# A change to a kernel

A Trainium2 kernel in raw Bass. Each change is traced through the code before it is run; then its result is given, and at the end why.

## The inputs

The reference program's inputs, by name, type and shape:

~~~text
L0_attn_a_hidden_states: float32 [2, 1024, 512]
L0_attn_a_Wq: float32 [512, 512]
L0_attn_a_Wc: float32 [512, 64]
L0_attn_a_Wk: float32 [64, 512]
L0_attn_a_Wv: float32 [64, 512]
L0_attn_a_Wo: float32 [512, 512]
L0_attn_b_w_attn: float32 [512, 1536]
L0_attn_b_b_attn: float32 [1536]
L0_attn_b_w_proj: float32 [512, 512]
L0_attn_b_b_proj: float32 [512]
L0_ffn_lora_A: float32 [8, 16, 512]
L0_ffn_lora_B: float32 [8, 512, 16]
L0_ffn_W: float32 [512, 512]
L0_ffn_bias: float32 [512]
L0_ffn_lora_weights: float32 [8]
~~~

## The kernel

This version passes the check below. Parts that the changes do not touch are left out, as marked.

~~~python
from contextlib import ExitStack
import numpy as np
import concourse.bass as bass
from concourse import mybir
ALU = mybir.AluOpType
ACT = mybir.ActivationFunctionType
AX = mybir.AxisListType
BF16 = mybir.dt.bfloat16
F32 = mybir.dt.float32
P = 128
B, S, D = 2, 1024, 512
H, DH = 32, 16
LATENT = 64
RANKS = 128
T = B * S
TILES = T // P
CHUNK = 512
NC = T // CHUNK
TPC = CHUNK // P
KC = D // P
GH = 4
GPB = H // GH
NG = B * GPB
GD = GH * DH
VW = 32
EPS = 1e-5
LORA_SCALE = 2.0
NEG = -1e30
LOWEST = -3e38
BANKS = 8
Q_PARTS = (0, 0, 0, 1, 1, 2)
K_PARTS = (0, 1, 2, 0, 1, 0)
SROWS = DH * len(Q_PARTS)
LEAD = 2
SLOTS = 3
PEELED_FRONT = 1
LOOPED = 12
def wait_past(e, sem, value):
    if not isinstance(value, int) or value > 0:
        e.wait_ge(sem, value)
def attention(nc, tag, causal, scale, consts, q_d, k_d, v_d, o_d, z_d, alibi_d):
    units = [(qh, kt) for qh in range(2) for kt in range((4 * (qh + 1)) if causal else 8)]
    NU = len(units)
    pieces = []
    for h in range(GH):
        for qt in range(8):
            for half in range(2):
                n = min(CHUNK, P * (qt + 1) - CHUNK * half) if causal else CHUNK
                if n > 0:
                    pieces.append((h, qt, half, n))
    NPC = len(pieces)
    PPU = NPC // NU
    al = 3 if causal else 0
    crow = SROWS + al
    rows = crow + 3
    TPU = 2
    NT = NU * TPU
    NP = 4
    MXB = 3
    LOAD = 16 * 2 * len(Q_PARTS) + (16 if causal else 0)
    SETS = SLOTS * (2 if causal else 1) + 1
    STORES = 16 * (GH + 1)
    SHIFT = 16 * 3 * 4
    first_of = {qh: min(u for u in range(NU) if units[u][0] == qh) for qh in range(2)}
    last_of = {qh: max(u for u in range(NU) if units[u][0] == qh) for qh in range(2)}
    LINKS = 5
    with ExitStack() as ctx:
        def sb(name, shape, dt):
            return ctx.enter_context(nc.sbuf_tensor(f"{tag}_{name}", shape, dt))
        def sem(name):
            return ctx.enter_context(nc.semaphore(f"{tag}_{name}"))
        q_sb = [sb(f"q{j}", [rows, GH * S], BF16) for j in range(SLOTS)]
        k_sb = [sb(f"k{j}", [rows, GH * S], BF16) for j in range(SLOTS)]
        v_sb = [sb(f"v{j}", [P, 8, GH * VW], F32) for j in range(SLOTS)]
        p_sb = sb("p", [P, NP, 2, CHUNK], F32)
        o_sb = sb("o", [P, 2, CHUNK], F32)
        mxp = sb("mxp", [P, GH * 8, 2], F32)
        negm = sb("negm", [P, GH * 8], F32)
        rest = sb("rest", [P, GH * 8], F32)
        cparts = sb("cparts", [P, 3, GH * 8], BF16)
        cturned = sb("cturned", [P, 3, GH * 8], BF16)
        ps_s = ctx.enter_context(nc.psum_tensor(f"{tag}_ps_s", [P, 4, CHUNK], F32))
        ps_m = ctx.enter_context(nc.psum_tensor(f"{tag}_ps_m", [P, MXB, CHUNK], F32))
        ps_o = ctx.enter_context(nc.psum_tensor(f"{tag}_ps_o", [P, CHUNK], F32))
        rows_set = sem("rows_set")
        qk_loaded = [sem(f"qk_loaded{j}") for j in range(SLOTS)]
        v_loaded = [sem(f"v_loaded{j}") for j in range(SLOTS)]
        piece_ready = sem("piece_ready")
        piece_taken = sem("piece_taken")
        chain = sem("chain")
        shift_ready = sem("shift_ready")
        shift_loaded = sem("shift_loaded")
        score_ready = sem("score_ready")
        exp_done = sem("exp_done")
        pv_done = sem("pv_done")
        out_copied = sem("out_copied")
        out_stored = [sem(f"out_stored{qh}") for qh in range(2)]
        block = ctx.enter_context(nc.Block())
        @block.sync
        def _(sp):
            def load(g, j):
                for r, part in enumerate(Q_PARTS):
                    sp.dma_start(
                        q_sb[j][DH * r:DH * (r + 1), :].rearrange("d (h t) -> d h t", h=GH),
                        q_d[part, bass.ds(g * GD, GD), :].rearrange("(h d) t -> d h t", d=DH),
                    ).then_inc(qk_loaded[j], 16)
                for r, part in enumerate(K_PARTS):
                    sp.dma_start(
                        k_sb[j][DH * r:DH * (r + 1), :].rearrange("d (h t) -> d h t", h=GH),
                        k_d[part, bass.ds(g * GD, GD), :].rearrange("(h d) t -> d h t", d=DH),
                    ).then_inc(qk_loaded[j], 16)
                if causal:
                    sp.dma_start(k_sb[j][SROWS:crow, :], alibi_d[bass.ds(g * al, al), :]).then_inc(qk_loaded[j], 16)
                sp.dma_start(v_sb[j][:, :, :], v_d[bass.ds(g * P, P), :].rearrange("p (k c) -> p k c", k=8)
                             ).then_inc(v_loaded[j], 16)
            def shift_rows(g, j):
                sp.wait_ge(shift_ready, g + 1)
                for w in range(3):
                    row = q_sb[j][crow + w:crow + w + 1, :].rearrange("w (n i c) -> w n i c", n=GH * 8, i=4)
                    for i in range(4):
                        sp.dma_start(row[:, :, i, :], cturned[32 * i:32 * (i + 1), w, :]).then_inc(shift_loaded, 16)
            def store(s, qh):
                sp.wait_ge(out_copied, 2 * s + qh + 1)
                half = slice(qh * CHUNK, (qh + 1) * CHUNK)
                for h in range(GH):
                    sp.dma_start(o_d[bass.ds(s * GD + h * DH, DH), half],
                                 o_sb[VW * h:VW * h + DH, qh, :]).then_inc(out_stored[qh], 16)
                sp.dma_start(z_d[qh, bass.ds(s * GH, GH), :], o_sb[DH:P:VW, qh, :]).then_inc(out_stored[qh], 16)
            def step(s, j, ahead=True, loads=True):
                store(s, 0)
                if ahead:
                    shift_rows(s + 1, (j + 1) % SLOTS)
                store(s, 1)
                if loads:
                    sp.wait_ge(pv_done, NU * (s + 1))
                    load(s + SLOTS, j)
            if causal:
                sp.wait_ge(rows_set, SETS)
            for g in range(SLOTS):
                load(g, g)
            shift_rows(0, 0)
            step(0, 0)
            with sp.Fori(0, LOOPED // SLOTS) as turn:
                for n in range(SLOTS):
                    step(turn * SLOTS + (n + PEELED_FRONT), (n + PEELED_FRONT) % SLOTS)
            for s in range(PEELED_FRONT + LOOPED, NG):
                step(s, s % SLOTS, ahead=s + 1 < NG, loads=s + SLOTS < NG)
            for qh in range(2):
                sp.wait_ge(out_stored[qh], STORES * NG)
        @block.tensor
        def _(pe):
            def loads(turn, n):
                return n // SLOTS + 1 if turn is None else turn + (n // SLOTS + 1)
            def maxima(g, j, lo, hi, turn, n):
                for i in range(lo, hi):
                    h, qt, half, keys = pieces[i]
                    bank = (NPC * j + i) % MXB
                    if i == 0:
                        pe.wait_ge(qk_loaded[j], loads(turn, n) * LOAD)
                    wait_past(pe, piece_taken, g * NPC + (i - MXB + 1))
                    q = q_sb[j][0:crow, h * S + qt * P:h * S + (qt + 1) * P]
                    k = k_sb[j][0:crow, h * S + half * CHUNK:h * S + half * CHUNK + keys]
                    diagonal = causal and half == qt // 4
                    if diagonal:
                        pe.matmul(ps_m[:, bank, keys - P:keys], consts["ident_bf"][:, :],
                                  consts["mask_qk"][:, :], start=True, stop=False, skip_group_check=True)
                    pe.matmul(ps_m[:, bank, 0:keys], q, k, start=not diagonal, stop=True,
                              skip_group_check=diagonal).then_inc(piece_ready, 1)
            def scores(s, j, u, pair):
                qh, kt = units[u]
                off = max(0, P * kt - CHUNK * qh) if causal else 0
                diagonal = causal and P * kt >= CHUNK * qh
                if u == 0 and pair == 0:
                    pe.wait_ge(shift_loaded, s * SHIFT + SHIFT)
                wait_past(pe, exp_done, s * NT + (2 * u + pair - 1))
                for h in (2 * pair, 2 * pair + 1):
                    k = k_sb[j][0:rows, h * S + kt * P:h * S + (kt + 1) * P]
                    q = q_sb[j][0:rows, h * S + qh * CHUNK + off:h * S + (qh + 1) * CHUNK]
                    if diagonal:
                        pe.matmul(ps_s[:, h, off:off + P], consts["ident_bf"][:, :],
                                  consts["mask_kq"][:, :], start=True, stop=False, skip_group_check=True)
                    mm = pe.matmul(ps_s[:, h, off:CHUNK], k, q, start=not diagonal, stop=True,
                                   skip_group_check=diagonal)
                mm.then_inc(score_ready, 1)
            def values(s, j, u, turn, n):
                qh, kt = units[u]
                off = max(0, P * kt - CHUNK * qh) if causal else 0
                pe.wait_ge(exp_done, s * NT + (2 * u + 2))
                if u == 0:
                    pe.wait_ge(v_loaded[j], loads(turn, n) * 16)
                if u == first_of[qh]:
                    wait_past(pe, out_copied, 2 * s + qh)
                for h in range(GH):
                    mm = pe.matmul(ps_o[VW * h:VW * (h + 1), off:CHUNK], v_sb[j][:, kt, VW * h:VW * (h + 1)],
                                   p_sb[:, (2 * u + h // 2) % NP, h % 2, off:CHUNK],
                                   start=(u == first_of[qh]), stop=(u == last_of[qh]))
                mm.then_inc(pv_done, 1)
            def step(s, j, turn=None, n=0):
                for u in range(NU):
                    past, share = (u + LEAD) // NU + 1, (u + LEAD) % NU * PPU
                    def ahead(lo, hi):
                        if turn is not None or s + past < NG:
                            maxima(s + past, (j + past) % SLOTS, share + lo, share + hi, turn, n + past)
                    scores(s, j, u, 0)
                    ahead(0, PPU // 4)
                    scores(s, j, u, 1)
                    ahead(PPU // 4, PPU // 2)
                    if u:
                        values(s, j, u - 1, turn, n)
                    ahead(PPU // 2, PPU)
                values(s, j, NU - 1, turn, n)
            pe.wait_ge(rows_set, SETS)
            maxima(0, 0, 0, NPC, None, 0)
            maxima(1, 1, 0, PPU * LEAD, None, 1)
            step(0, 0)
            with pe.Fori(0, LOOPED // SLOTS) as turn:
                for n in range(PEELED_FRONT, PEELED_FRONT + SLOTS):
                    step(turn * SLOTS + n, n % SLOTS, turn, n)
            for s in range(PEELED_FRONT + LOOPED, NG):
                step(s, s % SLOTS, None, s)
        @block.scalar
        def _(act):
            def copy_out(s, qh):
                act.wait_ge(pv_done, s * NU + (last_of[qh] + 1))
                wait_past(act, out_stored[qh], s * STORES)
                act.activation(o_sb[:, qh, :], ps_o[:, :], ACT.Copy).then_inc(out_copied, 1)
            def step(s):
                for u, (qh, kt) in enumerate(units):
                    off = max(0, P * kt - CHUNK * qh) if causal else 0
                    wait_past(act, pv_done, s * NU + (u - 1))
                    for pair in range(2):
                        act.wait_ge(score_ready, s * NT + (2 * u + pair + 1))
                        act.activation(p_sb[:, (2 * u + pair) % NP, :, off:CHUNK],
                                       ps_s[:, 2 * pair:2 * pair + 2, off:CHUNK], ACT.Exp,
                                       scale=scale).then_inc(exp_done, 1)
                    if u == last_of[0] + 1:
                        copy_out(s, 0)
                copy_out(s, 1)
            step(0)
            with act.Fori(0, LOOPED) as turn:
                step(turn + PEELED_FRONT)
            for s in range(PEELED_FRONT + LOOPED, NG):
                step(s)
        @block.vector
        def _(dve):
            def reduce_piece(g, j, i):
                h, qt, half, keys = pieces[i]
                dve.wait_ge(piece_ready, g * NPC + (i + 1))
                dve.tensor_reduce(mxp[:, 8 * h + qt, half:half + 1], ps_m[:, (NPC * j + i) % MXB, 0:keys],
                                  AX.X, ALU.max).then_inc(piece_taken, 1)
            def shift(g):
                def link(ins, n):
                    ins.then_inc(chain, 1)
                    dve.wait_ge(chain, g * LINKS + (n + 1))
                dve.wait_ge(piece_taken, g * NPC + NPC)
                wait_past(dve, shift_ready, g)
                link(dve.tensor_reduce(negm[:, :], mxp[:, :, :], AX.X, ALU.max, negate=True), 0)
                link(dve.tensor_copy(cparts[:, 0, :], negm[:, :]), 1)
                link(dve.tensor_tensor(rest[:, :], negm[:, :], cparts[:, 0, :], ALU.subtract), 2)
                link(dve.tensor_copy(cparts[:, 1, :], rest[:, :]), 3)
                link(dve.tensor_tensor(cparts[:, 2, :], rest[:, :], cparts[:, 1, :], ALU.subtract), 4)
                wait_past(dve, shift_loaded, g * SHIFT)
                dve.transpose(cturned[:, :, :], cparts[:, :, :]).then_inc(shift_ready, 1)
            def step(s, j, ahead=True, beyond=True):
                if ahead:
                    for i in range(PPU * LEAD, NPC):
                        reduce_piece(s + 1, (j + 1) % SLOTS, i)
                    shift(s + 1)
                if beyond:
                    for i in range(PPU * LEAD):
                        reduce_piece(s + 2, (j + 2) % SLOTS, i)
            for j in range(SLOTS):
                dve.memset(k_sb[j][SROWS:rows, :], 1.0).then_inc(rows_set, 1)
                if causal:
                    dve.memset(q_sb[j][SROWS:rows, :], 1.0).then_inc(rows_set, 1)
            dve.memset(mxp[:, :, :], LOWEST).then_inc(rows_set, 1)
            dve.wait_ge(rows_set, SETS)
            for i in range(NPC):
                reduce_piece(0, 0, i)
            shift(0)
            for i in range(PPU * LEAD):
                reduce_piece(1, 1, i)
            step(0, 0)
            with dve.Fori(0, LOOPED // SLOTS) as turn:
                for n in range(SLOTS):
                    step(turn * SLOTS + (n + PEELED_FRONT), (n + PEELED_FRONT) % SLOTS)
            for s in range(PEELED_FRONT + LOOPED, NG):
                step(s, s % SLOTS, ahead=s + 1 < NG, beyond=s + 2 < NG)
def bank_plan(tasks):
    return {task: (n % BANKS, n // BANKS) for n, task in enumerate(tasks)}
class Banks:
    def __init__(self, nc, ctx, tag, tasks):
        self.place = bank_plan(tasks)
        assert len(self.place) == len(tasks)
        self.ps = ctx.enter_context(nc.psum_tensor(f"{tag}_ps", [P, BANKS, CHUNK], F32))
        self.full = [ctx.enter_context(nc.semaphore(f"{tag}_full{b}")) for b in range(BANKS)]
        self.drained = [ctx.enter_context(nc.semaphore(f"{tag}_drained{b}")) for b in range(BANKS)]
    def out(self, task):
        return self.ps[:, self.place[task][0], :]
    def wait_empty(self, pe, task):
        bank, before = self.place[task]
        if before:
            pe.wait_ge(self.drained[bank], before)
    def wait_full(self, e, task):
        bank, before = self.place[task]
        e.wait_ge(self.full[bank], before + 1)
    def wait_drained(self, e, task):
        bank, before = self.place[task]
        e.wait_ge(self.drained[bank], before + 1)
    def fill(self, task):
        return self.full[self.place[task][0]]
    def drain(self, task):
        return self.drained[self.place[task][0]]
class Norm:
    def __init__(self, nc, ctx, tag, x_sb, consts):
        def sb(name, shape):
            return ctx.enter_context(nc.sbuf_tensor(f"{tag}_{name}", shape, F32))
        def sem(name):
            return ctx.enter_context(nc.semaphore(f"{tag}_{name}"))
        self.x_sb, self.minus_half = x_sb, consts["minus_half"]
        self.stats = sb("stats", [P, TPC, 6])
        self.mv = sb("mv", [P, TPC, 2])
# ... lines 323 to 330 left out
    def vector(self, dve, nth, c):
# ... lines 332 to 337 left out
        dve.wait_ge(self.steps, base + 2 * TPC)
        dve.tensor_scalar(self.var[:, :], self.mv[:, :, 1], EPS, None, ALU.add).then_inc(self.var_ready, 1)
        dve.wait_ge(self.rstd_ready, nth + 1)
        for t in range(TPC):
            dve.tensor_scalar(self.xn[:, nth % 2, t, :], self.x_sb[:, c * TPC + t, :], self.mv[:, t, 0:1],
                              self.rstd[:, t:t + 1], ALU.subtract, ALU.mult).then_inc(self.xn_ready, 1)
    def gpsimd(self, pool, nth):
        pool.wait_ge(self.var_ready, nth + 1)
        pool.tensor_tensor(self.rstd[:, :], self.var[:, :], self.minus_half[:, 0:TPC],
                           ALU.pow).then_inc(self.rstd_ready, 1)
    def transposes(self, pe, banks, nth, tasks, ident):
        for kc, task in enumerate(tasks):
            banks.wait_empty(pe, task)
            for t in range(TPC):
                if kc == 0:
                    pe.wait_ge(self.xn_ready, nth * TPC + t + 1)
                mm = pe.transpose(banks.out(task)[:, t * P:(t + 1) * P],
                                  self.xn[:, nth % 2, t, kc * P:(kc + 1) * P], ident[:, :])
            mm.then_inc(banks.fill(task), 1)
def project_a(nc, env):
    x_sb, w, consts = env["x_sb"], env["w"], env["consts"]
    order = ["loraB"] + [("fold", kc) for kc in range(KC)]
    turn_tasks = {c: [("turn", c, kc) for kc in range(KC)] for c in range(NC)}
    order += turn_tasks[0]
    for c in range(NC):
        order += [("q", c, m) for m in range(KC)] + [("latent", c)]
        order += turn_tasks[c + 1] if c + 1 < NC else []
        order += [("rotated", c, m) for m in range(KC)]
        order += [("k", c, m) for m in range(KC)]
        order += [("v", c, t) for t in range(TPC)]
        order += [("rotated", c, KC + m) for m in range(KC)]
    MIX, PARTS = 3, 4
    PT = 2 * KC
    def plain_task(c, i):
        return ("q", c, i) if i < KC else ("k", c, i - KC)
    with ExitStack() as ctx:
        def sb(name, shape, dt=F32):
            return ctx.enter_context(nc.sbuf_tensor(f"pa_{name}", shape, dt))
        def sem(name):
            return ctx.enter_context(nc.semaphore(f"pa_{name}"))
        banks = Banks(nc, ctx, "pa", order)
        norm = Norm(nc, ctx, "pa", x_sb, consts)
        w_raw = w["proj"]
        lora_a = sb("lora_a", [RANKS, D])
# ... lines 382 to 392 left out
        roped = sb("roped", [P, MIX, CHUNK])
        rest = sb("rest", [P, MIX, CHUNK])
        parts = sb("parts", [P, PARTS, 3, CHUNK], BF16)
        vt = sb("vt", [P, 2, H, VW])
# ... lines 397 to 413 left out
        def _(sp):
# ... lines 415 to 442 left out
            for c in range(NC):
                b, half = c // 2, c % 2
                def store_v():
                    for t in range(TPC):
                        n = c * TPC + t
                        banks.wait_drained(sp, ("v", c, t))
                        sp.dma_start(
                            env["va_d"].rearrange("(g p) (k c) -> p g k c", p=P, k=8)[
                                :, b * GPB:(b + 1) * GPB, half * TPC + t, :],
                            vt[:, n % 2, :, :].rearrange("p (g h) c -> p g (h c)", h=GH)).then_inc(v_stored[n % 2], 16)
                for i in range(PT):
                    n = c * PT + i
                    sp.wait_ge(low_ready, n + 1)
                    dst = env["qa_d"] if i < KC else env["ka_d"]
                    row = b * D + (i % KC) * P
                    sp.dma_start(dst[:, row:row + P, half * CHUNK:(half + 1) * CHUNK].rearrange("w d t -> d w t"),
                                 parts[:, n % PARTS, :, :]).then_inc(parts_stored[n % PARTS], 16)
                    if i == 1:
                        store_v()
                    if c == 0 and i == 0:
                        banks.wait_full(sp, ("fold", KC - 1))
                        for dst, src in late:
                            sp.dma_start(dst, src).then_inc(late_loaded, 16)
                        sp.dma_start(w["bqk"][:, :], env["b_attn"][0:2 * D].rearrange("(m p) -> p m", p=P),
                                     allow_slow_non_contiguous=True).then_inc(late_loaded, 16)
            for i in range(PARTS):
                sp.wait_ge(parts_stored[i], 16 * (NC * PT // PARTS))
# ... lines 470 to 473 left out
        def _(pe):
            ident = consts["ident"]
            pe.wait_ge(lora_loaded, 16 * (KC + 2))
            for ot in range(KC):
                mm = pe.transpose(banks.out("loraB")[:, ot * P:(ot + 1) * P], lora_b[:, ot, :], ident[:, :])
            mm.then_inc(banks.fill("loraB"), 1)
            banks.wait_drained(pe, "loraB")
            pe.wait_ge(w_loaded, 16)
            for kc in range(KC):
                out = banks.out(("fold", kc))
                for ot in range(KC):
                    pe.matmul(out[:, ot * P:(ot + 1) * P], w_raw[:, ot, kc * P:(kc + 1) * P], ident[:, :],
                              start=(ot == 0), stop=False, skip_group_check=True)
                mm = pe.matmul(out, lora_a[:, kc * P:(kc + 1) * P], lora_bt[:, :], start=False, stop=True,
                               skip_group_check=True)
                mm.then_inc(banks.fill(("fold", kc)), 1)
            norm.transposes(pe, banks, 0, turn_tasks[0], ident)
            pe.wait_ge(attn_loaded, 64)
            pe.wait_ge(table_loaded, 48)
            for c in range(NC):
                def rotated(i):
                    task = ("rotated", c, i)
                    banks.wait_empty(pe, task)
                    banks.wait_drained(pe, plain_task(c, i))
                    pe.matmul(banks.out(task), rot[:, :], plain[:, i, :],
                              start=True, stop=True).then_inc(banks.fill(task), 1)
                for task in turn_tasks[c]:
                    banks.wait_drained(pe, task)
                for m in range(KC):
                    task = ("q", c, m)
                    banks.wait_empty(pe, task)
                    for kc in range(KC):
                        mm = pe.matmul(banks.out(task), w["q"][:, kc, m * P:(m + 1) * P], xnt[:, c % 2, kc, :],
                                       start=(kc == 0), stop=(kc == KC - 1))
                    mm.then_inc(banks.fill(task), 1)
                task = ("latent", c)
                banks.wait_empty(pe, task)
                for kc in range(KC):
                    mm = pe.matmul(banks.out(task)[0:LATENT, :], w["c"][:, kc, :], xnt[:, c % 2, kc, :],
                                   start=(kc == 0), stop=(kc == KC - 1))
                mm.then_inc(banks.fill(task), 1)
                if c + 1 < NC:
                    norm.transposes(pe, banks, c + 1, turn_tasks[c + 1], ident)
                for m in range(KC):
                    rotated(m)
                banks.wait_drained(pe, ("latent", c))
                for m in range(KC):
                    task = ("k", c, m)
                    banks.wait_empty(pe, task)
                    pe.matmul(banks.out(task), w["k"][:, m * P:(m + 1) * P], latent[:, c % 2, :],
                              start=True, stop=True).then_inc(banks.fill(task), 1)
                for t in range(TPC):
                    task = ("v", c, t)
                    banks.wait_empty(pe, task)
                    pe.matmul(banks.out(task), latent[:, c % 2, t * P:(t + 1) * P], w["v"][:, :],
                              start=True, stop=True).then_inc(banks.fill(task), 1)
                for m in range(KC):
                    rotated(KC + m)
        @block.scalar
        def _(act):
            def copy(dst, task):
                banks.wait_full(act, task)
                act.activation(dst, banks.out(task), ACT.Copy).then_inc(banks.drain(task), 1)
            def copy_plain(c, i):
                if c:
                    act.wait_ge(roped_ready, (c - 1) * PT + i + 1)
                copy(plain[:, i, :], plain_task(c, i))
            def high(c, i):
                n = c * PT + i
                if n >= PARTS:
                    act.wait_ge(parts_stored[n % PARTS], 16 * (n // PARTS))
                act.wait_ge(roped_ready, n + 1)
                act.activation(parts[:, n % PARTS, 0, :], roped[:, n % MIX, :], ACT.Copy).then_inc(high_ready, 1)
            def middle(c, i):
                n = c * PT + i
                act.wait_ge(rest_ready, n + 1)
                act.activation(parts[:, n % PARTS, 1, :], rest[:, n % MIX, :], ACT.Copy).then_inc(middle_ready, 1)
            def turned(c):
                for kc, task in enumerate(turn_tasks[c]):
                    copy(xnt[:, c % 2, kc, :], task)
            for kc in range(KC):
                copy(w["eff"][:, kc, :], ("fold", kc))
            turned(0)
            act.wait_ge(ones_set, 1)
            for c in range(NC):
                for i in range(KC):
                    copy_plain(c, i)
                banks.wait_full(act, ("latent", c))
                act.activation(latent[:, c % 2, :], banks.out(("latent", c))[0:LATENT, :],
                               ACT.Copy).then_inc(banks.drain(("latent", c)), 1)
                if c + 1 < NC:
                    turned(c + 1)
                for i in range(KC):
                    high(c, i)
                    if i:
                        middle(c, i - 1)
                    copy_plain(c, KC + i)
                for t in range(TPC):
                    n = c * TPC + t
                    if n >= 2:
                        act.wait_ge(v_stored[n % 2], 16 * (n // 2))
                    task = ("v", c, t)
                    banks.wait_full(act, task)
                    act.activation(vt[:, n % 2, :, 0:DH], banks.out(task).rearrange("p (h d) -> p h d", d=DH),
                                   ACT.Copy).then_inc(banks.drain(task), 1)
                for i in range(KC, PT):
                    high(c, i)
                    middle(c, i - 1)
                middle(c, PT - 1)
        @block.gpsimd
        def _(pool):
            pool.memset(vt[:, :, :, :], 1.0).then_inc(ones_set, 1)
            def times_cos(c, i):
                n = c * PT + i
                if n >= MIX:
                    pool.wait_ge(roped_ready, n - MIX + 1)
                if n == 0:
                    pool.wait_ge(table_loaded, 48)
                banks.wait_drained(pool, plain_task(c, i))
                at = (c % 2) * CHUNK
                pool.tensor_tensor(by_cos[:, n % MIX, :], plain[:, i, :], cos[:, at:at + CHUNK],
                                   ALU.mult).then_inc(cos_ready, 1)
            norm.gpsimd(pool, 0)
            norm.gpsimd(pool, 1)
            for c in range(NC):
                for i in range(KC):
                    times_cos(c, i)
                if c + 2 < NC:
                    norm.gpsimd(pool, c + 2)
                for i in range(KC, PT):
                    times_cos(c, i)
        @block.vector
        def _(dve):
            def rope(c, i):
                n = c * PT + i
                task = ("rotated", c, i)
                at = (c % 2) * CHUNK
                banks.wait_full(dve, task)
                if n == 0:
                    dve.wait_ge(table_loaded, 48)
                if n:
                    dve.wait_ge(roped_ready, n)
                dve.tensor_tensor(by_sin[:, :], banks.out(task), sin[:, at:at + CHUNK],
                                  ALU.mult).then_inc(banks.drain(task), 1)
                banks.wait_drained(dve, task)
                dve.wait_ge(cos_ready, n + 1)
                dve.tensor_tensor(roped[:, n % MIX, :], by_cos[:, n % MIX, :], by_sin[:, :],
                                  ALU.add).then_inc(roped_ready, 1)
            def less_high(n):
                dve.wait_ge(high_ready, n + 1)
                dve.tensor_tensor(rest[:, n % MIX, :], roped[:, n % MIX, :], parts[:, n % PARTS, 0, :],
                                  ALU.subtract).then_inc(rest_ready, 1)
            def low(n):
                dve.wait_ge(middle_ready, n + 1)
                dve.tensor_tensor(parts[:, n % PARTS, 2, :], rest[:, n % MIX, :], parts[:, n % PARTS, 1, :],
                                  ALU.subtract).then_inc(low_ready, 1)
            def normalise(c):
                dve.wait_ge(x_loaded[c], 16)
                norm.vector(dve, c, c)
            normalise(0)
            dve.wait_ge(lora_loaded, 16 * (KC + 2))
            banks.wait_full(dve, "loraB")
            dve.tensor_scalar(lora_bt[:, :], banks.out("loraB"), coef[:, 0:1], LORA_SCALE,
                              ALU.mult, ALU.mult).then_inc(banks.drain("loraB"), 1)
            normalise(1)
            for c in range(NC):
                for i in range(PT):
                    n = c * PT + i
                    if i == KC and c + 2 < NC:
                        banks.wait_full(dve, turn_tasks[c][-1])
                        normalise(c + 2)
                    rope(c, i)
                    if i >= 1:
                        less_high(n - 1)
                    if i >= 2:
                        low(n - 2)
                less_high(c * PT + PT - 1)
                low(c * PT + PT - 2)
                low(c * PT + PT - 1)
def output_and_ffn(nc, env, tag, o_d, z_d, rz_d, w_out, out_bias, nxt):
    x_sb, w, consts = env["x_sb"], env["w"], env["consts"]
    STEPS = NC + (2 if nxt else 1)
    MIX, PARTS, PT = 3, 4, 2 * KC
# ... lines 657 to 659 left out
    for k in range(STEPS):
        if k < NC:
            order += [("o", k, t) for t in range(TPC)]
        if 0 <= k - 1 < NC:
            order += f_turns[k - 1] + [("f", k - 1, t) for t in range(TPC)]
        if nxt and 0 <= k - 2 < NC:
            order += q_turns[k - 2] + [("qk", k - 2, m) for m in range(PT)] + [("v", k - 2, t) for t in range(TPC)]
    with ExitStack() as ctx:
        def sb(name, shape, dt=F32):
            return ctx.enter_context(nc.sbuf_tensor(f"{tag}_{name}", shape, dt))
        def sem(name):
            return ctx.enter_context(nc.semaphore(f"{tag}_{name}"))
        banks = Banks(nc, ctx, tag, order)
        f_norm = Norm(nc, ctx, tag + "_f", x_sb, consts)
        z_sb = sb("z", [P, NC, P])
        rz_sb = sb("rz", [P, NC, P])
# ... lines 676 to 685 left out
        if nxt:
            q_norm = Norm(nc, ctx, tag + "_q", x_sb, consts)
            q_xnt = sb("q_xnt", [P, 2, KC, CHUNK])
            rest = sb("rest", [P, MIX, CHUNK])
            parts = sb("parts", [P, PARTS, 3, CHUNK], BF16)
            vt = sb("vt", [P, 2, H, VW])
# ... lines 692 to 696 left out
            v_stored = [sem(f"v_stored{i}") for i in range(2)]
        added_per_chunk = TPC * (2 if out_bias is not None else 1)
        o_added, f_added, n = {}, {}, 0
        for k in range(STEPS):
            if k < NC and out_bias is not None:
                n += TPC
                o_added[k] = n
# ... lines 704 to 708 left out
        def _(sp):
            def chunk_of(t, c):
                return t[c % 2, (c // 2) * H:(c // 2 + 1) * H, :].rearrange("h (a t) -> (h a) t", t=P)
            def load_output(c):
                b, half = c // 2, c % 2
                sp.dma_start(o_sb[:, c % 2, :, :],
                             o_d[b * D:(b + 1) * D, half * CHUNK:(half + 1) * CHUNK].rearrange("(k p) t -> p k t", p=P)
                             ).then_inc(o_loaded[c % 2], 16)
                sp.wait_ge(rz_stored, 16 * NC)
                if c:
                    sp.wait_ge(o_scaled, KC * c)
                for kc in range(KC):
                    heads = rz_d[half, b * H + kc * (P // DH):b * H + (kc + 1) * (P // DH), :]
                    sp.dma_start(rzt[:, kc, :],
                                 heads.unsqueeze(1).broadcast_to([P // DH, DH, CHUNK])
                                 ).then_inc(o_loaded[c % 2], 16)
            for c in range(NC):
                sp.dma_start(z_sb[:, c, :], chunk_of(z_d, c)).then_inc(z_loaded, 16)
            for c in range(NC):
                sp.wait_ge(rz_ready, c + 1)
                sp.dma_start(chunk_of(rz_d, c), rz_sb[:, c, :]).then_inc(rz_stored, 16)
            for c in range(2):
                load_output(c)
            for k in range(STEPS):
                if k + 2 < NC:
                    banks.wait_full(sp, ("o", k, TPC - 1))
                    load_output(k + 2)
                c = k - 1
                if not nxt and 0 <= c < NC:
                    for t in range(TPC):
                        sp.wait_ge(added, f_added[c] - TPC + t + 1)
                        row = (c * TPC + t) * P
                        sp.dma_start(env["out"][row:row + P, :], x_sb[:, c * TPC + t, :]).then_inc(out_stored, 16)
                c = k - 2
                if nxt and 0 <= c < NC:
                    b, half = c // 2, c % 2
                    for i in range(PT):
                        n = c * PT + i
                        sp.wait_ge(low_ready, n + 1)
                        dst = env["qb_d"] if i < KC else env["kb_d"]
                        row = b * D + (i % KC) * P
                        sp.dma_start(dst[:, row:row + P, half * CHUNK:(half + 1) * CHUNK].rearrange("w d t -> d w t"),
                                     parts[:, n % PARTS, :, :]).then_inc(parts_stored[n % PARTS], 16)
                    for t in range(TPC):
                        n = c * TPC + t
                        banks.wait_drained(sp, ("v", c, t))
                        sp.dma_start(
                            env["vb_d"].rearrange("(g p) (k c) -> p g k c", p=P, k=8)[
                                :, b * GPB:(b + 1) * GPB, half * TPC + t, :],
                            vt[:, n % 2, :, :].rearrange("p (g h) c -> p g (h c)", h=GH)).then_inc(v_stored[n % 2], 16)
            if nxt:
                for i in range(PARTS):
                    sp.wait_ge(parts_stored[i], 16 * (NC * PT // PARTS))
                for i in range(2):
                    sp.wait_ge(v_stored[i], 16 * (NC * TPC // 2))
            else:
                sp.wait_ge(out_stored, 16 * TILES)
        @block.tensor
        def _(pe):
            ident = consts["ident"]
            def natural(kind, c, lhs, weights):
                for t in range(TPC):
                    task = (kind, c, t)
                    banks.wait_empty(pe, task)
                    for kc in range(KC):
                        mm = pe.matmul(banks.out(task), lhs(kc)[:, t * P:(t + 1) * P], weights(kc),
                                       start=(kc == 0), stop=(kc == KC - 1))
                    mm.then_inc(banks.fill(task), 1)
            for k in range(STEPS):
                if k < NC:
                    pe.wait_ge(o_scaled, KC * (k + 1))
                    natural("o", k, lambda kc: o_sb[:, k % 2, kc, :], lambda kc: w_out[:, kc, :])
                c = k - 1
                if 0 <= c < NC:
                    f_norm.transposes(pe, banks, c, f_turns[c], ident)
                    for task in f_turns[c]:
                        banks.wait_drained(pe, task)
                    natural("f", c, lambda kc: f_xnt[:, c % 2, kc, :], lambda kc: w["eff"][:, kc, :])
                c = k - 2
                if nxt and 0 <= c < NC:
                    q_norm.transposes(pe, banks, c, q_turns[c], ident)
                    for task in q_turns[c]:
                        banks.wait_drained(pe, task)
                    for m in range(PT):
                        task = ("qk", c, m)
                        banks.wait_empty(pe, task)
                        for kc in range(KC):
                            mm = pe.matmul(banks.out(task), w["qkv"][:, kc, m * P:(m + 1) * P],
                                           q_xnt[:, c % 2, kc, :], start=(kc == 0), stop=(kc == KC - 1))
                        mm.then_inc(banks.fill(task), 1)
                    natural("v", c, lambda kc: q_xnt[:, c % 2, kc, :], lambda kc: w["qkv"][:, kc, 2 * D:3 * D])
        @block.scalar
        def _(act):
            def turned(xnt, c, tasks):
                for kc, task in enumerate(tasks):
                    banks.wait_full(act, task)
                    act.activation(xnt[:, c % 2, kc, :], banks.out(task), ACT.Copy).then_inc(banks.drain(task), 1)
            def high(c, i):
                n = c * PT + i
                if n >= PARTS:
                    act.wait_ge(parts_stored[n % PARTS], 16 * (n // PARTS))
                banks.wait_full(act, ("qk", c, i))
                act.activation(parts[:, n % PARTS, 0, :], banks.out(("qk", c, i)), ACT.Identity,
                               bias=w["bqk"][:, i:i + 1]).then_inc(high_ready, 1)
            def middle(c, i):
                n = c * PT + i
                banks.wait_drained(act, ("qk", c, i))
                act.activation(parts[:, n % PARTS, 1, :], rest[:, n % MIX, :], ACT.Copy).then_inc(middle_ready, 1)
            for k in range(STEPS):
                if 0 <= k - 1 < NC:
                    turned(f_xnt, k - 1, f_turns[k - 1])
                c = k - 2
                if nxt and 0 <= c < NC:
                    turned(q_xnt, c, q_turns[c])
                    for i in range(PT):
                        high(c, i)
                        if i:
                            middle(c, i - 1)
                    middle(c, PT - 1)
        @block.gpsimd
        def _(pool):
            if nxt:
                pool.memset(vt[:, :, :, :], 1.0).then_inc(ones_set, 1)
            for k in range(STEPS):
                if k < NC:
                    f_norm.gpsimd(pool, k)
                if nxt and 0 <= k - 1 < NC:
                    q_norm.gpsimd(pool, k - 1)
        @block.vector
        def _(dve):
            def scale_output(c):
                dve.wait_ge(o_loaded[c % 2], 16 * (KC + 1) * (c // 2 + 1))
                for kc in range(KC):
                    dve.tensor_tensor(o_sb[:, c % 2, kc, :], o_sb[:, c % 2, kc, :], rzt[:, kc, :],
                                      ALU.mult).then_inc(o_scaled, 1)
            def residual(kind, c, bias, counts):
                for t in range(TPC):
                    task, tile = (kind, c, t), x_sb[:, c * TPC + t, :]
                    banks.wait_full(dve, task)
                    dve.tensor_tensor(tile, banks.out(task), tile, ALU.add).then_inc(banks.drain(task), 1)
                for t in range(TPC):
                    task, tile = (kind, c, t), x_sb[:, c * TPC + t, :]
                    banks.wait_drained(dve, task)
                    if bias is not None:
                        dve.tensor_tensor(tile, tile, bias[:, :], ALU.add).then_inc(added, 1)
                if bias is not None:
                    dve.wait_ge(added, counts[c])
            def less_high(c, i):
                n, task = c * PT + i, ("qk", c, i)
                dve.wait_ge(high_ready, n + 1)
                if n >= MIX:
                    dve.wait_ge(low_ready, n - MIX + 1)
                dve.scalar_tensor_tensor(out=rest[:, n % MIX, :], in0=banks.out(task), scalar=w["bqk"][:, i:i + 1],
                                         in1=parts[:, n % PARTS, 0, :], op0=ALU.add,
                                         op1=ALU.subtract).then_inc(banks.drain(task), 1)
            def low(c, i):
                n = c * PT + i
                dve.wait_ge(middle_ready, n + 1)
                dve.tensor_tensor(parts[:, n % PARTS, 2, :], rest[:, n % MIX, :], parts[:, n % PARTS, 1, :],
                                  ALU.subtract).then_inc(low_ready, 1)
            def value(c, t):
                n, task = c * TPC + t, ("v", c, t)
                if n >= 2:
                    dve.wait_ge(v_stored[n % 2], 16 * (n // 2))
                banks.wait_full(dve, task)
                dve.tensor_tensor(vt[:, n % 2, :, 0:DH], banks.out(task).rearrange("p (h d) -> p h d", d=DH),
                                  w["bv"][:, :].rearrange("p (h d) -> p h d", d=DH),
                                  ALU.add).then_inc(banks.drain(task), 1)
# ... lines 877 to 882 left out
            for k in range(STEPS):
# ... lines 884 to 897 left out
                c = k - 2
                if nxt and 0 <= c < NC:
                    for i in range(PT):
                        less_high(c, i)
# ... lines 902 to 906 left out
def build(nc, ins, out):
# ... lines 908 to 918 left out
    for a in "ab":
        env[f"q{a}_d"] = nc.dram_tensor(f"q{a}_parts", [3, B * D, S], BF16).ap()
        env[f"k{a}_d"] = nc.dram_tensor(f"k{a}_parts", [3, B * D, S], BF16).ap()
        env[f"v{a}_d"] = nc.dram_tensor(f"v{a}_groups", [NG * P, 8 * GH * VW], F32).ap()
        env[f"o{a}_d"] = nc.dram_tensor(f"o{a}_sums", [B * D, S], F32).ap()
        env[f"z{a}_d"] = nc.dram_tensor(f"z{a}_sums", [2, B * H, CHUNK], F32).ap()
        env[f"rz{a}_d"] = nc.dram_tensor(f"z{a}_reciprocals", [2, B * H, CHUNK], F32).ap()
    with ExitStack() as ctx:
        def sb(name, shape, dt=F32):
            return ctx.enter_context(nc.sbuf_tensor(name, shape, dt))
# ... lines 929 to 934 left out
        consts = env["consts"] = {
            "ident": sb("ident", [P, P]), "minus_half": sb("minus_half", [P, 8]),
            "ident_bf": sb("ident_bf", [P, P], BF16), "mask_qk": sb("mask_qk", [P, P], BF16),
            "mask_kq": sb("mask_kq", [P, P], BF16),
        }
        consts_loaded = ctx.enter_context(nc.semaphore("consts_loaded"))
        names = ("ident", "minus_half", "ident_bf", "mask_qk", "mask_kq")
        with nc.Block() as block:
            @block.sync
            def _(sp):
                for name in names:
                    sp.dma_start(consts[name][:, :], ins[name]).then_inc(consts_loaded, 16)
                sp.wait_ge(consts_loaded, 16 * len(names))
        with ExitStack() as early:
            w = env["w"]
            for name, shape in (("q", [P, KC, D]), ("c", [P, KC, LATENT]), ("k", [LATENT, D]), ("v", [LATENT, D])):
                w[name] = early.enter_context(nc.sbuf_tensor(f"w_{name}", shape, F32))
# ... lines 952 to 958 left out
def in_parts(x, dtype):
    high = x.astype(dtype)
    middle = (x - high.astype(np.float32)).astype(dtype)
    low = (x - high.astype(np.float32) - middle.astype(np.float32)).astype(dtype)
    return high, middle, low
def shape_constants():
# ... lines 965 to 981 left out
    return {
        "cos": np.tile(np.cos(angle), (P // DH, 1)).astype(np.float32),
        "sin": np.tile(np.sin(angle), (P // DH, 1)).astype(np.float32),
# ... lines 985 to 992 left out
NAMES = ["L0_attn_a_hidden_states", "L0_attn_a_Wq", "L0_attn_a_Wc", "L0_attn_a_Wk", "L0_attn_a_Wv",
         "L0_attn_a_Wo", "L0_attn_b_w_attn", "L0_attn_b_b_attn", "L0_attn_b_w_proj", "L0_attn_b_b_proj",
         "L0_ffn_lora_A", "L0_ffn_lora_B", "L0_ffn_W", "L0_ffn_bias", "L0_ffn_lora_weights"]
def kernel(**inputs):
# ... lines 997 to 1002 left out
    for name, a in host.items():
        arrays[f"in_{name}"] = a
        ins[name] = nc.dram_tensor(f"in_{name}", a.shape, mybir.dt.from_np(a.dtype), kind="ExternalInput").ap()
    out = nc.dram_tensor("out", (B, S, D), F32, kind="ExternalOutput").ap()
# ... lines 1007 to 1010 left out
~~~

## The check

Each version is built for the chip and then run in the instruction-level simulator with its race detector on. The run must end, and the outputs must be finite and agree with the reference within bounds. A version can fail by a data race, a semaphore race, a deadlock, NaN or inf, wrong values, a read of memory that it has not written, or a refusal by the build. The simulator fills memory that was never written with NaN and refuses most reads of bytes that still belong to an earlier tile.

## Change 1, to the kernel above

~~~diff
--- before.py
+++ after.py
@@ -31,7 +31,7 @@
 Q_PARTS = (0, 0, 0, 1, 1, 2)
 K_PARTS = (0, 1, 2, 0, 1, 0)
 SROWS = DH * len(Q_PARTS)
-LEAD = 2
+LEAD = 3
 SLOTS = 3
 PEELED_FRONT = 1
 LOOPED = 12
@@ -60,10 +60,21 @@
     LOAD = 16 * 2 * len(Q_PARTS) + (16 if causal else 0)
     SETS = SLOTS * (2 if causal else 1) + 1
     STORES = 16 * (GH + 1)
-    SHIFT = 16 * 3 * 4
+    ITEMS = NPC + 1
     first_of = {qh: min(u for u in range(NU) if units[u][0] == qh) for qh in range(2)}
     last_of = {qh: max(u for u in range(NU) if units[u][0] == qh) for qh in range(2)}
-    LINKS = 5
+    LINKS = 4
+    def item(g, i):
+        if isinstance(g, int) and g == 0:
+            return i
+        return g * ITEMS + (i - 1 if i < PPU else i)
+    def turned_item(g):
+        if isinstance(g, int) and g == NG - 1:
+            return NG * ITEMS - 1
+        return g * ITEMS + (ITEMS + PPU - 1)
+    def bank_of(g, j, i):
+        at = g if isinstance(g, int) else j + SLOTS
+        return (turned_item(at) if i == "turned" else item(at, i)) % MXB
     with ExitStack() as ctx:
         def sb(name, shape, dt):
             return ctx.enter_context(nc.sbuf_tensor(f"{tag}_{name}", shape, dt))
@@ -78,7 +89,7 @@
         negm = sb("negm", [P, GH * 8], F32)
         rest = sb("rest", [P, GH * 8], F32)
         cparts = sb("cparts", [P, 3, GH * 8], BF16)
-        cturned = sb("cturned", [P, 3, GH * 8], BF16)
+        cturned = sb("cturned", [3 * GH * 8, P], BF16)
         ps_s = ctx.enter_context(nc.psum_tensor(f"{tag}_ps_s", [P, 4, CHUNK], F32))
         ps_m = ctx.enter_context(nc.psum_tensor(f"{tag}_ps_m", [P, MXB, CHUNK], F32))
         ps_o = ctx.enter_context(nc.psum_tensor(f"{tag}_ps_o", [P, CHUNK], F32))
@@ -88,7 +99,7 @@
         piece_ready = sem("piece_ready")
         piece_taken = sem("piece_taken")
         chain = sem("chain")
-        shift_ready = sem("shift_ready")
+        parts_ready = sem("parts_ready")
         shift_loaded = sem("shift_loaded")
         score_ready = sem("score_ready")
         exp_done = sem("exp_done")
@@ -114,11 +125,9 @@
                 sp.dma_start(v_sb[j][:, :, :], v_d[bass.ds(g * P, P), :].rearrange("p (k c) -> p k c", k=8)
                              ).then_inc(v_loaded[j], 16)
             def shift_rows(g, j):
-                sp.wait_ge(shift_ready, g + 1)
-                for w in range(3):
-                    row = q_sb[j][crow + w:crow + w + 1, :].rearrange("w (n i c) -> w n i c", n=GH * 8, i=4)
-                    for i in range(4):
-                        sp.dma_start(row[:, :, i, :], cturned[32 * i:32 * (i + 1), w, :]).then_inc(shift_loaded, 16)
+                sp.wait_ge(piece_taken, turned_item(g) + 1)
+                sp.dma_start(q_sb[j][crow:crow + 3, :].rearrange("w (n q) -> w n q", n=GH * 8),
+                             cturned[:, :]).then_inc(shift_loaded, 16)
             def store(s, qh):
                 sp.wait_ge(out_copied, 2 * s + qh + 1)
                 half = slice(qh * CHUNK, (qh + 1) * CHUNK)
@@ -154,10 +163,10 @@
             def maxima(g, j, lo, hi, turn, n):
                 for i in range(lo, hi):
                     h, qt, half, keys = pieces[i]
-                    bank = (NPC * j + i) % MXB
+                    bank = bank_of(g, j, i)
                     if i == 0:
                         pe.wait_ge(qk_loaded[j], loads(turn, n) * LOAD)
-                    wait_past(pe, piece_taken, g * NPC + (i - MXB + 1))
+                    wait_past(pe, piece_taken, item(g, i) + (1 - MXB))
                     q = q_sb[j][0:crow, h * S + qt * P:h * S + (qt + 1) * P]
                     k = k_sb[j][0:crow, h * S + half * CHUNK:h * S + half * CHUNK + keys]
                     diagonal = causal and half == qt // 4
@@ -166,12 +175,18 @@
                                   consts["mask_qk"][:, :], start=True, stop=False, skip_group_check=True)
                     pe.matmul(ps_m[:, bank, 0:keys], q, k, start=not diagonal, stop=True,
                               skip_group_check=diagonal).then_inc(piece_ready, 1)
+            def turn_maxima(g, j):
+                pe.wait_ge(parts_ready, g + 1)
+                pe.wait_ge(piece_taken, turned_item(g) + (1 - MXB))
+                out = ps_m[:, bank_of(g, j, "turned"), 0:P // 2].bitcast(BF16)
+                pe.transpose(out[0:3 * GH * 8, :], cparts[:, :, :].rearrange("p w n -> p (w n)"),
+                             consts["ident_bf"][:, :]).then_inc(piece_ready, 1)
             def scores(s, j, u, pair):
                 qh, kt = units[u]
                 off = max(0, P * kt - CHUNK * qh) if causal else 0
                 diagonal = causal and P * kt >= CHUNK * qh
                 if u == 0 and pair == 0:
-                    pe.wait_ge(shift_loaded, s * SHIFT + SHIFT)
+                    pe.wait_ge(shift_loaded, s * 16 + 16)
                 wait_past(pe, exp_done, s * NT + (2 * u + pair - 1))
                 for h in (2 * pair, 2 * pair + 1):
                     k = k_sb[j][0:rows, h * S + kt * P:h * S + (kt + 1) * P]
@@ -208,10 +223,14 @@
                     if u:
                         values(s, j, u - 1, turn, n)
                     ahead(PPU // 2, PPU)
+                    if share == 0 and (turn is not None or s + past <= NG):
+                        turn_maxima(s + past - 1, (j + past - 1) % SLOTS)
                 values(s, j, NU - 1, turn, n)
             pe.wait_ge(rows_set, SETS)
             maxima(0, 0, 0, NPC, None, 0)
-            maxima(1, 1, 0, PPU * LEAD, None, 1)
+            maxima(1, 1, 0, PPU, None, 1)
+            turn_maxima(0, 0)
+            maxima(1, 1, PPU, PPU * LEAD, None, 1)
             step(0, 0)
             with pe.Fori(0, LOOPED // SLOTS) as turn:
                 for n in range(PEELED_FRONT, PEELED_FRONT + SLOTS):
@@ -245,30 +264,39 @@
         def _(dve):
             def reduce_piece(g, j, i):
                 h, qt, half, keys = pieces[i]
-                dve.wait_ge(piece_ready, g * NPC + (i + 1))
-                dve.tensor_reduce(mxp[:, 8 * h + qt, half:half + 1], ps_m[:, (NPC * j + i) % MXB, 0:keys],
+                dve.wait_ge(piece_ready, item(g, i) + 1)
+                dve.tensor_reduce(mxp[:, 8 * h + qt, half:half + 1], ps_m[:, bank_of(g, j, i), 0:keys],
                                   AX.X, ALU.max).then_inc(piece_taken, 1)
-            def shift(g):
+            def parts_of_maxima(g):
                 def link(ins, n):
                     ins.then_inc(chain, 1)
                     dve.wait_ge(chain, g * LINKS + (n + 1))
-                dve.wait_ge(piece_taken, g * NPC + NPC)
-                wait_past(dve, shift_ready, g)
+                dve.wait_ge(piece_taken, item(g, NPC - 1) + 1)
                 link(dve.tensor_reduce(negm[:, :], mxp[:, :, :], AX.X, ALU.max, negate=True), 0)
                 link(dve.tensor_copy(cparts[:, 0, :], negm[:, :]), 1)
                 link(dve.tensor_tensor(rest[:, :], negm[:, :], cparts[:, 0, :], ALU.subtract), 2)
                 link(dve.tensor_copy(cparts[:, 1, :], rest[:, :]), 3)
-                link(dve.tensor_tensor(cparts[:, 2, :], rest[:, :], cparts[:, 1, :], ALU.subtract), 4)
-                wait_past(dve, shift_loaded, g * SHIFT)
-                dve.transpose(cturned[:, :, :], cparts[:, :, :]).then_inc(shift_ready, 1)
+                dve.tensor_tensor(cparts[:, 2, :], rest[:, :], cparts[:, 1, :],
+                                  ALU.subtract).then_inc(parts_ready, 1)
+            def copy_turned(g, j):
+                dve.wait_ge(piece_ready, turned_item(g) + 1)
+                wait_past(dve, shift_loaded, g * 16)
+                out = ps_m[:, bank_of(g, j, "turned"), 0:P // 2].bitcast(BF16)
+                dve.tensor_copy(cturned[:, :], out[0:3 * GH * 8, :]).then_inc(piece_taken, 1)
+            def lead(g, j, pieces_too=True):
+                if pieces_too:
+                    for i in range(PPU):
+                        reduce_piece(g, j, i)
+                copy_turned(g - 1, (j - 1) % SLOTS)
+                if pieces_too:
+                    for i in range(PPU, PPU * LEAD):
+                        reduce_piece(g, j, i)
             def step(s, j, ahead=True, beyond=True):
                 if ahead:
                     for i in range(PPU * LEAD, NPC):
                         reduce_piece(s + 1, (j + 1) % SLOTS, i)
-                    shift(s + 1)
-                if beyond:
-                    for i in range(PPU * LEAD):
-                        reduce_piece(s + 2, (j + 2) % SLOTS, i)
+                    parts_of_maxima(s + 1)
+                    lead(s + 2, (j + 2) % SLOTS, beyond)
             for j in range(SLOTS):
                 dve.memset(k_sb[j][SROWS:rows, :], 1.0).then_inc(rows_set, 1)
                 if causal:
@@ -277,9 +305,8 @@
             dve.wait_ge(rows_set, SETS)
             for i in range(NPC):
                 reduce_piece(0, 0, i)
-            shift(0)
-            for i in range(PPU * LEAD):
-                reduce_piece(1, 1, i)
+            parts_of_maxima(0)
+            lead(1, 1)
             step(0, 0)
             with dve.Fori(0, LOOPED // SLOTS) as turn:
                 for n in range(SLOTS):
~~~

### Trace

1. Hunks in order.
   - `LEAD` goes from 2 to 3.
   - `SHIFT` goes; `ITEMS`, `item`, `turned_item` and `bank_of` come; `LINKS` becomes 4.
   - `cturned` becomes `[96, 128]` BF16.
   - `shift_ready` is replaced by `parts_ready`.
   - `shift_rows` becomes one DMA, gated on `piece_taken`.
   - `maxima` uses `bank_of` and `item` for its `ps_m` bank and wait.
   - New `turn_maxima`: a PE transpose of `cparts` into a `ps_m` bank.
   - `scores` waits `s * 16 + 16`.
   - PE `step` and the PE prologue call `turn_maxima`.
   - DVE: `reduce_piece` is renumbered, `shift` splits into `parts_of_maxima` and `copy_turned`, and `lead` orders them.

2. Numbering. Non-causal: NU=16, NPC=64, PPU=4, ITEMS=65. Causal: NU=12, NPC=48 (12 pieces per head), PPU=4, ITEMS=49. NG=16.
   - Group 0 takes items 0..63. `item(1, 0..3)` = 65+i-1 = 64..67, `turned_item(0)` = 68, `item(1, 4)` = 69, `item(1, 63)` = 128.
   - Then `item(2, 0)` = 129, `item(2, 3)` = 132, `turned_item(1)` = 133, `item(2, 4)` = 134.
   - The end: `item(15, 63)` = 1038, `turned_item(15)` = 1039.
   - Causal: 48..51, then turned 52, then 53. There is no gap or repeat.

3. Does PE issue in that order? The prologue does (0, all), (1, 0..3), turn 0, (1, 4..11). In step s at u=0, share = 3·4 = 12, so PE continues at (s+1, 12). At u=12 it does 60..63. At u=13, past=2 and share=0, so it does (s+2, 0..3) and then `turn_maxima(s + 1)`. Then u=14 and 15 give 4..11. Causal reaches share 0 at u=9. At s=14, `s + past < NG` is false (16), so no pieces run, but `s + past <= NG` holds and turn 15 runs. At s=15, 17 fails. The order matches step 2.

4. Does DVE consume in the same order? Prologue: (0, all), `parts_of_maxima(0)`, then `lead(1, 1)`: 0..3, copy 0, 4..11. `step(s)`: (s+1, 12..63), parts s+1, then (s+2, 0..3), copy s+1, (s+2, 4..11). `step(14)` calls `lead(16, .., False)`, which only copies 15. `step(15)` has `ahead` false. This is identical to PE, so each count on `piece_ready` and `piece_taken` names one item.

5. Do banks agree between static and looped groups? `bank_of` uses `j + SLOTS` for a register g. g and j+3 differ by a multiple of 3, so the item numbers are equal modulo 3. Looped s is 1..12, so the looped transposed group reaches at most 13 and the pieces at most group 14. Neither special case (g=0, g=15) is reached, and j+3 is 3..5. For g=4, j=1: `item(4, 5)` = 265, bank 1, and the surrogate gives the same number. For the looped group 3 with j=0, the surrogate is 3. Equal.

6. Can PE overwrite a bank still being read? For item t PE waits `piece_taken >= t - 2`, so item t-3, the last user of that bank, is reduced or copied. Turn 68 waits 66, and items 0..65 are taken; bank 68%3=2 was last used by item 65. Item 71, the next in bank 2, waits 69, which includes the copy. That also closes a PE write meeting a DVE read in one bank, the collision that the Trainium skill's PSUM page warns of.

7. Is the transpose legal and correct? `ps_m[:, bank, 0:64]` viewed as BF16 is 128 elements wide. Output `out[0:96, :]`, input `[128, 96]` and identity `[128, 128]` BF16 fit `in.T @ identity`. The PSUM page states that a transpose writes the input dtype, and that even-length aligned unit-step runs land in place: 128 elements from a bank start qualify. It clears accumulation bits, but the next user of the bank begins with `start=True`, causal diagonals included. `ident_bf` is loaded in the constants block for both attentions.

8. Who writes `cparts` before the read? The first three parts operations and the copy into part 1 are linked through `chain`: g*4+1..g*4+4 with LINKS=4. The last writes part 2 and increments `parts_ready`; PE waits g+1. Closed.

9. The removed wait `wait_past(dve, shift_ready, g)` guarded `cparts`, and the fifth link guarded `rest`. Can group g overwrite them while PE still reads group g-1? `copy_turned(g-1)` precedes `parts_of_maxima(g)` on DVE and waits `piece_ready >= turned_item(g-1) + 1`, which the transpose raises at completion. That transpose itself waited for `parts_ready`, so the last subtraction is complete too. Both hazards are ordered through semaphores, not through queue order. `mxp` is rewritten only after link 0 was waited for.

10. `cturned`: the copy for g waits `shift_loaded >= 16g`, so the DMA for g-1 has finished reading. SP waits `piece_taken >= turned_item(g) + 1`: 69 for g=0, 134 for g=1, 1040 for g=15. Each is met only once the copy has completed. With one DMA in flight, 16 per group cannot be filled by another group's increments. PE `scores` waits 16(s+1), the full count.

11. Layout. The old rows placed partition 32i+c, part w, column n at `q_sb[crow+w, 128n+32i+c]`. The new source row 32w+n, column q goes to `q_sb[crow+w, 128n+q]` with q the partition. Same place. The shapes `[3, 32, 128]` and `[96, 128]` differ, but hold 12,288 elements in the same order; `rzt[:, kc, :]` of `[128, 512]` is already filled from `[8, 16, 512]`, the same kind of split. The destination's partition step is in dim 0 only, as the DMA rules require. Rows crow..crow+2 lie outside `maxima`'s `0:crow`; the slot's older scores ended before `pv_done >= NU*(s-1)` released its reload.

12. Can it deadlock? At u=13 of step s PE needs group s+2's load, issued in SP's step s-1 after `pv_done >= NU*s`, already reached. `turn_maxima(s+1)` needs DVE to finish group s+1, whose last pieces were issued at u=12. DVE's copy needs shift DMA s, which PE waited for at u=0. SP reaches `shift_rows(s+1)` after `store(s, 0)`, whose copy-out follows unit 7 (causal 3). Step s+1's scores then proceed. At the end, `shift_rows(15)` needs copy 15, made in `step(14)`. No cycle.

13. Space: `cturned` grows from 192 to 256 bytes per partition, small. The number of semaphores is unchanged. The looped code now subtracts one from register expressions (`g - 1`, `s + past - 1`); the printed lines add constants to such expressions, and nothing shown refuses a subtraction.

14. Weighing. No fault is found. The riskiest new access is the PE read of `cparts` against DVE's rewrite one group later; `dve.wait_ge(piece_ready, turned_item(g) + 1)` in `copy_turned` closes it. What remains is builder acceptance of the BF16 view of PSUM and of the regrouped DMA. The forecast is a pass.

Verdict before the run: it passes the check (chance of passing: 88 in 100).

### Result

The version passed the check.

## Why change 1 passed

A near version failed with a data race:

~~~text
PsumBankConflict: PSUM bank conflict (core 0): PE WRITE(a_ps_m) and the earlier DVE READ(a_ps_m) both use PSUM bank 5, partitions 0-31, and nothing orders them: the earlier instruction is DVE instruction #188 and engine PE is only synchronized with DVE instructions through #187.
Prior Instruction I-5315 : DVE TensorReduce wait:S[a_piece_ready]>=3 out=[dt.float32@a_mxp_set+2:[[64, 128], [1, 1]]] in=[dt.float32@a_ps_m_set+512:[[1536, 128], [1, 512]]] op=AluOpType.max axis=AxisListType.X  update:S[a_piece_taken]++1
[cut]
~~~

From that version to this one:

~~~diff
--- before.py
+++ after.py
@@ -74,6 +74,6 @@
         return g * ITEMS + (ITEMS + PPU - 1)
     def bank_of(g, j, i):
-        at = g if isinstance(g, int) else j
-        return (turned_item(at) if i == "turned" else item(at, i) if at else item(at + SLOTS, i)) % MXB
+        at = g if isinstance(g, int) else j + SLOTS
+        return (turned_item(at) if i == "turned" else item(at, i)) % MXB
     with ExitStack() as ctx:
         def sb(name, shape, dt):
~~~

The easy place to break is the bank rotation where static group 0 meets the looped groups. `maxima` waits for `item(g, i) + (1 - MXB)`, so two items sharing a bank must be at least three items apart. The code supplies that rule: the bank must be the true item number modulo 3.

`at = g if isinstance(g, int) else j + SLOTS` keeps it. Group 0 reaches `return i` in `item`. A looped group gets a surrogate of 3 to 5, equal to g modulo 3, and so the general formula.

The near version used the bare `j`, so static group 0 and a looped group with j = 0 both gave `at` 0. It sent both to `item(at + SLOTS, i)`. For static group 0 the non-causal numbers become 194, 195, 196, 197, 199, hence banks 2, 0, 1, 2, 1. Piece 4 returns to bank 1 two items after piece 2, while PE has waited only for `piece_taken` 2, which is pieces 0 and 1.

The message fits. The DVE read waits `a_piece_ready>=3`, which is piece 2, at offset 512, which is bank 1 of `ps_m`. PE is synchronized only through #187, one short of #188. The message prints no id for the PE write; it is likely piece 4. In this version pieces 0 to 4 use banks 0, 1, 2, 0, 1, and piece 4 follows piece 1, which the wait covers.

The trace in hindsight. The forecast was right. Steps 5 and 6 decided it together: 5 shows that the `j + SLOTS` surrogate keeps the item number modulo 3, and 6 that an item waits for the one three before it. Step 5 says the looped groups reach neither special case, which holds, but it does not work through static group 0, where the near version broke; steps 2 and 6 cover it with items 0..63.



The result settles the doubts of steps 13 and 14: the build accepted the BF16 view of PSUM, the regrouped DMA and the subtractions on register expressions. Step 7's reading of the PSUM page on transposes was not run on a chip.

To carry over. When a rotation over PSUM banks is renumbered and one group has an exceptional numbering, compute the banks of that group's first pieces and compare the reuse distance with the wait; a surrogate index for looped groups must not collide with the exceptional static one.
